# A change to a kernel

A Trainium2 kernel in Tile for eight cores. Each change is traced through the code before it is run; then its result is given, and at the end why.

## The inputs

From the reference program:

~~~python
kernel_name = 'mk_conv_seq_d1_conv_nhwc256_79adce'
def setup_float32(seed: int = 0):
    np.random.seed(seed)
    _w = jnp.asarray
    def _rec_inputs():
        import jax
        import jax.numpy as jnp
        _gk = jax.random.key(0)
        x = -0.0002928 + 1 * jax.random.normal(jax.random.fold_in(_gk, 1), (4, 64, 64, 256), jnp.float32)
        return x
    x = _rec_inputs()
    def _L0_conv_setup():
        import jax, jax.numpy as jnp
        import numpy as np
        key = jax.random.key(0)
        ks = jax.random.split(key, 8)
        B, W, H, C = (4, 64, 64, 256)
        C2 = C // 2
        s = 0.05
        x = jax.random.normal(ks[0], (B, W, H, C), dtype=jnp.float32)
        Wq = jax.random.normal(ks[1], (C, C2), dtype=jnp.float32) * s
        bq = jax.random.normal(ks[2], (C2,), dtype=jnp.float32) * s
        Wk = jax.random.normal(ks[3], (C, C2), dtype=jnp.float32) * s
        bk = jax.random.normal(ks[4], (C2,), dtype=jnp.float32) * s
        Wv = jax.random.normal(ks[5], (C, C), dtype=jnp.float32) * s
        bv = jax.random.normal(ks[6], (C,), dtype=jnp.float32) * s
        gamma = jnp.array([0.5], dtype=jnp.float32)
        return {'x': x, 'Wq': Wq, 'bq': bq, 'Wk': Wk, 'bk': bk, 'Wv': Wv, 'bv': bv, 'gamma': gamma}
    _L0_conv_all = _L0_conv_setup()
    _L0_conv_in = {k: v for k, v in _L0_conv_all.items() if k in ('Wq', 'bq', 'Wk', 'bk', 'Wv', 'bv', 'gamma', )}
    del _L0_conv_all
    return {
        "x": x,
        "L0_conv_Wq": _L0_conv_in["Wq"],
        "L0_conv_bq": _L0_conv_in["bq"],
        "L0_conv_Wk": _L0_conv_in["Wk"],
        "L0_conv_bk": _L0_conv_in["bk"],
        "L0_conv_Wv": _L0_conv_in["Wv"],
        "L0_conv_bv": _L0_conv_in["bv"],
        "L0_conv_gamma": _L0_conv_in["gamma"],
    }
def setup_inputs():
    return {k: jnp.asarray(v).astype(jnp.bfloat16) for k, v in setup_float32(0).items()}
~~~

## The kernel

This version passes the check below.

~~~python
from contextlib import ExitStack
from concourse import bass, masks, mybir
from concourse import replica_groups as RG
from concourse.libnrt import PhysicalAddress
F32 = mybir.dt.float32
I32 = mybir.dt.int32
BF16 = mybir.dt.bfloat16
ACTF = mybir.ActivationFunctionType
ALU = mybir.AluOpType
AX = mybir.AxisListType
ET = mybir.EngineType
CHUNKS = [(0, 512), (512, 512), (1024, 512), (1536, 256), (1792, 256)]
NP = 19
SUMLAG = 2.75
SPREAD = 3
S_MIN = 2.0**-80
S_MAX = 2.0**100
def input_shard_spec():
    return {"x": (("core_a", "core_b"), None, None, None)}
def _peer(arm, r):
    base = arm.logical - arm.logical % 8
    me = RG.logical_to_physical_core_id(arm.logical, arm.node_id_4)
    to = RG.logical_to_physical_core_id(base + r, arm.node_id_4)
    pa = PhysicalAddress.from_phys(to)
    mask = RG.get_dma_mask_from_physical(me, to)
    return dict(pid=pa.pnc, routing_id=arm.pa.rid, dma_engine_mask=mask)
def _n_engines(arm, src, dst):
    base = arm.logical - arm.logical % 8
    a = RG.logical_to_physical_core_id(base + src, arm.node_id_4)
    b = RG.logical_to_physical_core_id(base + dst, arm.node_id_4)
    return bin(RG.get_dma_mask_from_physical(a, b)).count("1")
def kernel(tc, ins, outs):
    nc = tc.nc
    x, out = ins["x"], outs[0]
    xf = x[:, :, :, :].flatten()
    nch = len(CHUNKS)
    h_v = nc.vector.partition_id() % 2
    slot_v = [h_v, 1 - h_v]
    h_a = nc.scalar.partition_id() % 2
    slot_a = [h_a, 1 - h_a]
    with (
        tc.sbuf_pool(name="const", bufs=1) as cp,
        tc.sbuf_pool(name="work", bufs=1) as wp,
        ExitStack() as main,
    ):
        ones = cp.tile([128, 512], BF16, name="ones")
        nc.vector.memset(ones[:], 1.0)
        one1 = cp.tile([1, 1], F32, name="one1")
        nc.vector.memset(one1[:], 1.0)
        ident = cp.tile([128, 128], BF16, name="ident")
        so = cp.tile([128, 2, 16, 128], BF16, name="so")
        xT = cp.tile([128, 2, 8, 2, 128], BF16, name="xT")
        xsrc = xf.rearrange("(c g k j e) -> c g k j e", c=128, g=2, k=2, j=8)
        xr = cp.tile([128, 2, 2, 1024], BF16, name="xr")
        xrsrc = xf.rearrange("(c g a k e) -> c g a k e", c=128, g=2, a=2, k=2)
        wqk = cp.tile([128, 2, 256], BF16, name="wqk")
        wv = cp.tile([128, 2, 256], BF16, name="wv")
        bqk = cp.tile([128, 256], BF16, name="bqk")
        bvt = cp.tile([128, 2], BF16, name="bvt")
        gam = cp.tile([128, 1], BF16, name="gam")
        gbv = cp.tile([128, 2], F32, name="gbv")
        gamf = cp.tile([128, 1], F32, name="gamf")
        tiny = cp.tile([128, 1], F32, name="tiny")
        with tc.high_priority():
            nc.gpsimd.dma_start(out=gam[:], in_=ins["L0_conv_gamma"][:].partition_broadcast(128))
            nc.gpsimd.dma_start(
                out=bvt[:], in_=ins["L0_conv_bv"][:].rearrange("(k p) -> p k", p=128), allow_slow_non_contiguous=True
            )
            masks.make_identity(nc, ident[:])
            nc.gpsimd.memset(tiny[:], 1e-35)
            nc.gpsimd.dma_start(out=bqk[:, 0:128], in_=ins["L0_conv_bq"][:].partition_broadcast(128))
        sh = cp.tile([128, 1], F32, name="sh")
        tl = cp.tile([1, 1], F32, name="tl")
        xn = cp.tile([128, 128], BF16, name="xn")
        for arm in tc.SwitchCoreId([ET.SP], n=128):
            k = arm.logical % 2
            for g in range(2):
                for j0 in range(0, 8, 4):
                    nc.sync.dma_start_transpose(
                        out=xT[:, g, j0 : j0 + 4].rearrange("p j k c -> p (j k) c"),
                        in_=xsrc[:, g, k, j0 : j0 + 4, :].rearrange("c j e -> c (j e)"),
                    )
            nc.sync.dma_start_transpose(out=xn[:], in_=xrsrc[:, 1, 1, k, 896:1024])
        def load_w(dst, name):
            nc.scalar.dma_start(out=dst, in_=ins[name][:, :].rearrange("(k p) d -> p k d", p=128))
        load_w(wqk[:, :, 128:256], "L0_conv_Wk")
        nc.scalar.dma_start(out=bqk[:, 128:256], in_=ins["L0_conv_bk"][:].partition_broadcast(128))
        load_w(wqk[:, :, 0:128], "L0_conv_Wq")
        load_w(wv[:], "L0_conv_Wv")
        nc.scalar.activation(out=tl[:], in_=one1[:], func=ACTF.Exp)
        Q = cp.tile([128, 16, 128], BF16, name="Q")
        Ks = cp.tile([128, 128], BF16, name="Ks")
        Ko, Kr = [cp.tile([128, 2, 8, 128], BF16, name=f"K{o}") for o in "or"]
        Vo, Vr = [cp.tile([128, 2, 4, 2, 256], BF16, name=f"V{o}") for o in "or"]
        wl = CHUNKS[-1][1]
        units = [(ci, 0, 2, 0, CHUNKS[ci][1]) for ci in range(nch - 2)]
        units += [(nch - 2, g, 1, 0, CHUNKS[-2][1]) for g in range(2)]
        units += [(nch - 1, 0, 1, 0, wl), (nch - 1, 1, 1, 0, 128), (nch - 1, 1, 1, 128, 64), (nch - 1, 1, 1, 192, 64)]
        part_w = [u[4] for u in units]
        part_w[-4:-2] = [128, 64]
        tail = len(units) - 5
        n_tail = sum(u[4] // w for u, w in zip(units[tail:], part_w[tail:]))
        recv = [cp.tile([128, 8, gn, cw], BF16, name=f"recv{i}") for i, (_, _, gn, _, cw) in enumerate(units)]
        lim = cp.tile([128, 16], F32, name="lim")
        flag = cp.tile([128, 16], BF16, name="flag")
        fall = cp.tile([128, 8, 16], BF16, name="fall")
        fint = cp.tile([128, 1], I32, name="fint")
        def kt(rho):
            return (Kr if rho // 8 % 2 else Ko)[:, rho // 16, rho % 8, :]
        def vt(rho):
            return (Vr if rho // 16 else Vo)[:, rho // 8 % 2, rho % 8 // 2, rho % 2, :]
        Qf = Q[:].rearrange("c j d -> c (j d)")
        ov = ovs = out[:, :, :, :].rearrange("b w h c -> b (w h c)").rearrange(
            "b (c g a k n) -> c b k g a n", c=128, g=2, a=2, k=2
        )
        with tc.collective(
            replica_groups=[list(range(8))],
            shared_outs=[Kr[:], Vr[:], fall[:]] + [t[:] for t in recv],
            sems=4 + len(units),
        ) as cc, tc.manual_schedule(engines={ET.PE, ET.DVE, ET.Activation}):
            early_t, early_p = ExitStack(), ExitStack()
            tp = early_t.enter_context(tc.psum_pool(name="early_t", bufs=4))
            qp = early_p.enter_context(tc.psum_pool(name="early_p", bufs=4, side="right"))
            def ps_t(shape, dt=F32):
                return tp.tile(shape, dt, name="t", tag="t", bufs=4)
            def ps_p(shape, dt=F32):
                return qp.tile(shape, dt, name="q", tag="q", bufs=4)
            def ps_e(shape, dt=F32):
                return pe.tile(shape, dt, name="e", tag="e", bufs=2)
            def ps_a(shape, dt=F32):
                return pa.tile(shape, dt, name="a", tag="a", bufs=2)
            warm = ps_t([128, 512])
            for i in range(6):
                nc.tensor.matmul(warm[:], lhsT=ones[:, 0:128], rhs=ones[:], start=True, stop=True)
            bb = bqk[:].rearrange("c (a d) -> c a d", a=2)
            def proj(ps, g, js, c0, c1):
                for i, j in enumerate(js):
                    for k in range(2):
                        nc.tensor.matmul(
                            ps[:, i, :],
                            lhsT=xT[:, g, j, k, :],
                            rhs=wqk[:, k, c0:c1],
                            start=k == 0,
                            stop=k == 1,
                        )
            def kput(ps, g, j0, nj):
                nc.vector.tensor_tensor(
                    out=Ko[:, bass.ds(slot_v[g], 1), j0 : j0 + nj, :].rearrange("c o j d -> c (o j) d"),
                    in0=ps,
                    in1=bb[:, 1:2, :].to_broadcast([128, nj, 128]),
                    op=ALU.add,
                )
            def qput(ps, g, q):
                i0 = g * 8 + 4 * q
                nc.vector.tensor_tensor(
                    out=Q[:, i0 : i0 + 4, :], in0=ps, in1=bb[:, 0:1, :].to_broadcast([128, 4, 128]), op=ALU.add
                )
            def qproj(g, q):
                ps = ps_a([128, 4, 128])
                proj(ps, g, range(4 * q, 4 * q + 4), 0, 128)
                qput(ps[:], g, q)
            vput = []
            def vproj(jp, e, dve=False, alloc=ps_a):
                ps = alloc([128, 2, 256])
                for jj in range(2):
                    for k in range(2):
                        nc.tensor.matmul(
                            ps[:, jj, :],
                            lhsT=wv[:, k, e * 128 : (e + 1) * 128],
                            rhs=xT[:, :, 2 * jp + jj, k, :],
                            start=k == 0,
                            stop=k == 1,
                        )
                jl = 2 * jp % 4
                dst = Vo[:, bass.ds((slot_v if dve else slot_a)[jp // 2], 1), jl : jl + 2, e, :].rearrange(
                    "p o j c -> p (o j) c"
                )
                if dve:
                    put = nc.vector.tensor_scalar(
                        out=dst, in0=ps[:], scalar1=gamf[:, 0:1], scalar2=gbv[:, e : e + 1],
                        op0=ALU.mult, op1=ALU.add,
                    )
                    if jp == 1:
                        tc.declare_no_dep(put.ins, vput[-1].ins, reason="the other half of d', whatever the slot")
                else:
                    put = nc.scalar.activation(
                        out=dst, in_=ps[:], func=ACTF.Identity, bias=gbv[:, e : e + 1], scale=gamf[:, 0:1]
                    )
                vput.append(put)
            def send_k():
                for arm in tc.SwitchCoreId([ET.Pool], n=128):
                    r = arm.logical % 8
                    for i in range(2):
                        cc.remote_dma(Kr[:, i], Ko[:, 1 - i], remote_sem=cc.sems[0], **_peer(arm, r ^ 1))
                    cc.wait_inc(cc.sems[0], 2 * _n_engines(arm, r ^ 1, r), acquire=[Kr[:]])
            def send_v():
                for arm in tc.SwitchCoreId([ET.Pool], n=128):
                    r = arm.logical % 8
                    for i in range(2):
                        cc.remote_dma(Vr[:, i], Vo[:, 1 - i], remote_sem=cc.sems[1], **_peer(arm, r ^ 1))
                    for a in range(2):
                        nc.gpsimd.dma_start(out=xr[:, :, a, :], in_=xrsrc[:, :, a, r % 2, :])
                    cc.wait_inc(cc.sems[1], 2 * _n_engines(arm, r ^ 1, r), acquire=[Vr[:]])
            mx = wp.tile([128, 1], BF16, name="mx")
            m1 = wp.tile([1, 1], BF16, name="m1")
            nshift = cp.tile([128, 1], F32, name="nshift")
            def kproj(g, q):
                ps = ps_p([128, 4, 128])
                proj(ps, g, range(4 * q, 4 * q + 4), 128, 256)
                kput(ps[:], g, 4 * q, 4)
                return ps
            nc.scalar.copy(out=gamf[:], in_=gam[:])
            nc.scalar.activation(out=gbv[:], in_=bvt[:], func=ACTF.Copy, scale=gamf[:, 0:1])
            psk = kproj(0, 0)
            psq = ps_p([128, 4, 128])
            proj(psq, 0, range(4), 0, 128)
            nc.vector.tensor_tensor(out=Ks[:], in0=psk[:, 0, :], in1=bb[:, 1, :], op=ALU.add)
            qput(psq[:], 0, 0)
            kproj(0, 1)
            psq = ps_p([128, 4, 128])
            proj(psq, 0, range(4, 8), 0, 128)
            pse = ps_t([128, 256])
            nc.tensor.matmul(pse[:], lhsT=Ks[:], rhs=Qf[:, 0:256], start=True, stop=True)
            nc.vector.reduce_max(out=mx[:], in_=pse[:], axis=AX.X)
            qput(psq[:], 0, 1)
            v00 = ps_t([128, 2, 256])
            psk = ps_p([128, 4, 128])
            proj(psk, 1, range(4), 128, 256)
            kput(psk[:], 1, 0, 4)
            vproj(0, 0, alloc=lambda shape: v00)
            vproj(0, 1, alloc=ps_t)
            psm = ps_t([1, 128], BF16)
            nc.tensor.transpose(out=psm[:], in_=mx[:], identity=ident[:])
            nc.vector.reduce_max(out=m1[:], in_=psm[:], axis=AX.X)
            psk = ps_p([128, 4, 128])
            proj(psk, 1, range(4, 8), 128, 256)
            kput(psk[:], 1, 4, 4)
            send_k()
            psb = ps_t([128, 1])
            vproj(1, 0, alloc=ps_p)
            nc.tensor.matmul(psb[:], lhsT=ones[0:1, 0:128], rhs=m1[:], start=True, stop=True)
            nc.vector.tensor_scalar(out=sh[:], in0=psb[:], scalar1=-2.0, scalar2=80.0, op0=ALU.mult, op1=ALU.add)
            nc.vector.tensor_scalar(out=nshift[:], in0=psb[:], scalar1=-1.0, scalar2=16.0, op0=ALU.mult, op1=ALU.add)
            nc.vector.tensor_tensor(out=nshift[:], in0=nshift[:], in1=sh[:], op=ALU.min)
            vproj(1, 1, True, alloc=ps_p)
            early_t.close()
            pe = main.enter_context(tc.psum_pool(name="pe", bufs=2))
            fill = [
                lambda: None,
                lambda: (vproj(2, 0, True), qproj(1, 0)),
                lambda: vproj(2, 1, True),
                lambda: vproj(3, 0, True),
                lambda: (vproj(3, 1, True), send_v()),
                lambda: qproj(1, 1),
            ]
            steps = []
            for ci, (n0, w) in enumerate(CHUNKS):
                T = 1024 // w
                for t in range(0, 32, T):
                    steps.append((ci, n0, w, T, t))
            P, acc, acs, pair, rinv = {}, {}, {}, {}, {}
            sfin = {}
            todo = []
            def emit_e(i):
                ci, n0, w, T, t = steps[i]
                ps = ps_e([128, T, w])
                for u in range(T):
                    nc.tensor.matmul(ps[:, u, :], lhsT=kt(t + u), rhs=Qf[:, n0 : n0 + w], start=True, stop=True)
                p = wp.tile([128, T, w], BF16, name="p", tag="p", bufs=NP)
                nc.scalar.activation(out=p[:], in_=ps[:], func=ACTF.Exp, bias=nshift[:, 0:1], scale=1.0)
                P[i] = p
                if t // T % 2:
                    todo.append((i + (4 if i < 12 else 0), i))
            def fold(cur, m, w, dt):
                while m > 1:
                    m //= 2
                    nxt = wp.tile([128, m, w], dt, name="part", tag=f"part{m}{dt}", bufs=1)
                    nc.vector.tensor_tensor(out=nxt[:], in0=cur[:, 0:m, :], in1=cur[:, m : 2 * m, :], op=ALU.add)
                    cur = nxt
                return cur
            def emit_adds(i):
                ci, n0, w, T, t = steps[i]
                j = t // T
                p = P[i]
                pr = wp.tile([128, T, w], BF16, name="pr", tag="pr", bufs=2)
                nc.vector.tensor_tensor(out=pr[:], in0=P[i - 1][:], in1=p[:], op=ALU.add)
                if j == 1:
                    pair[ci] = pr
                    return
                if j == 3:
                    acs[ci] = wp.tile([128, T, w], F32, name="acs", tag="acs", bufs=2)
                src = pair[ci] if j == 3 else acs[ci]
                if ci == nch - 1 and t + T >= 32 - 2 * T:
                    if t + T < 32:
                        nc.vector.tensor_tensor(out=acs[ci][:], in0=src[:], in1=pr[:], op=ALU.add)
                        early = fold(acs[ci], T, w, F32)
                        acs[ci] = early
                    else:
                        late = fold(pr, T, w, BF16)
                        sb = wp.tile([128, 1, w], BF16, name="fold", tag="fold1", bufs=2)
                        nc.vector.tensor_tensor(out=sb[:], in0=src[:], in1=late[:], op=ALU.add)
                        sfin[i + 4] = (ci, sb, w)
                    return
                nc.vector.tensor_tensor(out=acs[ci][:], in0=src[:], in1=pr[:], op=ALU.add)
                if t + T == 32:
                    cur, m = acs[ci], T
                    while m > 1:
                        m //= 2
                        nxt = wp.tile([128, m, w], BF16 if m == 1 else F32, name="fold", tag=f"fold{m}", bufs=2)
                        nc.vector.tensor_tensor(out=nxt[:], in0=cur[:, 0:m, :], in1=cur[:, m : 2 * m, :], op=ALU.add)
                        cur = nxt
                    sfin[i + (4 if ci < SPREAD else 3)] = (ci, cur, w)
            def emit_sum(ci, sb, w):
                ps = ps_e([128, 2, 512])
                nb, b0 = w // 128, CHUNKS[ci][0] // 128
                for b in range(nb):
                    nc.tensor.matmul(
                        ps[:, 1, b : b + 1], lhsT=sb[:, 0, b * 128 : (b + 1) * 128], rhs=ones[:, 0:1],
                        start=True, stop=True,
                    )
                sums = lim[:, b0 : b0 + nb]
                if ci < SPREAD or ci == nch - 1:
                    nc.vector.tensor_scalar(out=sums, in0=ps[:, 1, 0:nb], scalar1=1e-35, scalar2=None, op0=ALU.add)
                else:
                    nc.scalar.activation(out=sums, in_=ps[:, 1, 0:nb], func=ACTF.Identity, bias=tiny[:, 0:1])
                col = wp.tile([128, nb], F32, name="col")
                nc.vector.reciprocal(out=col[:], in_=sums)
                if ci < SPREAD:
                    r = wp.tile([128, w], F32, name="rinv", tag="rinv", bufs=2)
                    rinv[ci] = [r[:, b * 128 : (b + 1) * 128] for b in range(nb)], r
                    row = nc.dram_tensor(f"row{ci}", [w], F32)
                    nc.gpsimd.dma_start(
                        out=row[:].rearrange("(b p) -> p b", p=128), in_=col[:], allow_slow_non_contiguous=True
                    )
                    nc.gpsimd.dma_start(out=r[:], in_=row[:].partition_broadcast(128))
                    return
                hl = []
                for b in range(nb):
                    hi = wp.tile([128, 128], BF16, name="hi", tag="hi", bufs=4)
                    nc.vector.tensor_scalar(
                        out=hi[:], in0=ident[:], scalar1=col[:, b : b + 1], scalar2=None, op0=ALU.mult
                    )
                    hl.append(hi)
                for b in range(nb):
                    lo = wp.tile([128, 128], BF16, name="lo", tag="lo", bufs=4)
                    nc.vector.scalar_tensor_tensor(
                        out=lo[:], in0=ident[:], scalar=col[:, b : b + 1], in1=hl[b][:],
                        op0=ALU.mult, op1=ALU.subtract,
                    )
                    hl[b] = hl[b], lo
                spread.append((i + 2, ci, hl))
            seed = [wp.tile([128, 64], BF16, name=f"seed{i}") for i in range(2)]
            def make_seed():
                nc.vector.tensor_scalar(
                    out=seed[0][:], in0=ident[:, 64:128], scalar1=lim[:, 15:16], scalar2=None, op0=ALU.mult
                )
                nc.vector.scalar_tensor_tensor(
                    out=seed[1][:], in0=ident[:, 64:128], scalar=lim[:, 15:16], in1=seed[0][:],
                    op0=ALU.mult, op1=ALU.subtract,
                )
            spread = []
            def emit_spread(bs):
                _, ci, hl = spread[0]
                if bs[0] == 0:
                    spread_ps.append(ps_e([128, 2, 512]))
                    n_r = 1 if len(bs) > 1 else 2
                    rs = [wp.tile([128, 256 // n_r], F32, name="rinv1", tag=f"rinv{n_r}", bufs=n_r) for _ in range(n_r)]
                    rinv[ci] = [rs[b if n_r > 1 else 0][:, 0 if n_r > 1 else b * 128 :][:, 0:128] for b in range(2)], rs[0]
                ps = spread_ps[-1]
                for b in bs:
                    hi, lo = hl[b]
                    nc.tensor.matmul(ps[:, b, 0:128], lhsT=ones[:, 0:128], rhs=hi[:], start=True, stop=False)
                    nc.tensor.matmul(ps[:, b, 0:128], lhsT=ones[:, 0:128], rhs=lo[:], start=False, stop=True)
                if len(bs) > 1:
                    nc.scalar.copy(out=rinv[ci][1][:].rearrange("p (b n) -> p b n", b=2), in_=ps[:, :, 0:128])
                else:
                    nc.scalar.copy(out=rinv[ci][0][bs[0]], in_=ps[:, bs[0], 0:128])
                    ready.append(True)
                if bs[-1] == 1:
                    spread.pop()
            spread_ps = []
            ready, held = [], []
            def make_flag():
                ok = wp.tile([128, 2, 16], F32, name="ok")
                nc.vector.tensor_scalar(out=ok[:, 0, :], in0=lim[:], scalar1=S_MIN, scalar2=None, op0=ALU.is_ge)
                nc.vector.tensor_scalar(out=ok[:, 1, :], in0=lim[:], scalar1=S_MAX, scalar2=None, op0=ALU.is_le)
                okm = wp.tile([128, 1], F32, name="okm")
                nc.vector.tensor_reduce(out=okm[:], in_=ok[:], axis=AX.XY, op=ALU.min)
                nc.vector.tensor_scalar(
                    out=flag[:], in0=okm[:].to_broadcast([128, 16]), scalar1=0.5, scalar2=None, op0=ALU.is_lt
                )
            def send_flag():
                sem = cc.sems[2 + len(units)]
                cc.remote_dma_broadcast_einops(fall[:], flag[:], remote_sem=sem, repeat="R p f -> S p R f")
                cc.wait_inc(sem, 16, acquire=[fall[:]])
            def put_scaled(ui, ps, c0, w):
                ci, g0, gn, u0, _ = units[ui]
                o = wp.tile([128, gn, w], F32, name="o", tag="o", bufs=2)
                blocks, whole = rinv[ci]
                scale = whole if w > 128 else blocks[c0 // 128][:, c0 % 128 :]
                seeded = ui == len(units) - 1
                nc.vector.tensor_tensor(
                    out=recv[ui][:, 0] if seeded else o[:], in0=ps,
                    in1=scale[:, 0:w].unsqueeze(1).to_broadcast([128, gn, w]),
                    op=ALU.mult,
                )
                return None if seeded else o
            def put_sum(ui, o, c0, w):
                ci, g0, gn, u0, _ = units[ui]
                n0 = CHUNKS[ci][0] + c0
                a0, nn = n0 // 1024, n0 % 1024
                eng = nc.gpsimd if ui == tail else nc.vector
                eng.tensor_tensor(
                    out=recv[ui][:, 0, :, c0 - u0 : c0 - u0 + w], in0=o[:],
                    in1=xr[:, g0 : g0 + gn, a0, nn : nn + w], op=ALU.add,
                )
            def finish_part(ui, ps, c0, w):
                scaled = put_scaled(ui, ps, c0, w)
                send_part(ui, scaled, c0, w)
            def send_part(ui, scaled, c0, w):
                ci, g0, gn, u0, uw = units[ui]
                rc = recv[ui]
                n0 = CHUNKS[ci][0] + u0
                a0, nn = n0 // 1024, n0 % 1024
                if scaled is not None:
                    put_sum(ui, scaled, c0, w)
                parts = uw // w
                last = c0 + w == u0 + uw
                final = ci == nch - 1
                for arm in tc.SwitchCoreId([ET.Pool] + [ET.SP] * last + [ET.Activation] * (final and last), n=128):
                    r = arm.logical % 8
                    if r != 0:
                        src, dst = rc[:, 0, :, c0 - u0 : c0 - u0 + w], rc[:, r, :, c0 - u0 : c0 - u0 + w]
                        if ui >= tail:
                            done = cc.sems[3 + len(units)]
                            cc.remote_dma(dst, src, remote_sem=cc.sems[2 + ui], local_sem=done, **_peer(arm, 0))
                            if ui == len(units) - 1:
                                cc.wait_inc(
                                    done, n_tail * _n_engines(arm, r, 0), block_collective=True,
                                    acquire_for_writing=[t[:, 0] for t in recv[tail:]],
                                )
                        else:
                            cc.remote_dma(dst, src, remote_sem=cc.sems[2 + ui], **_peer(arm, 0))
                    elif last:
                        cc.wait_inc(
                            cc.sems[2 + ui],
                            parts * sum(_n_engines(arm, s, 0) for s in range(1, 8)),
                            acquire=[rc[:, 1:8]],
                        )
                        for g in range(gn):
                            for k in range(2):
                                eng = nc.scalar if final and k else nc.sync
                                eng.dma_start(
                                    out=ov[:, :, k, g0 + g, a0, nn : nn + uw],
                                    in_=rc[:, :, g, :].rearrange("c (b k) n -> c b k n", k=2)[:, :, k, :],
                                )
            def finish(*part):
                if units[part[0]][0] == nch - 1 and not ready:
                    held.append(part)
                else:
                    finish_part(*part)
            av = []
            for ui, (ci, g0, gn, c0, cw) in enumerate(units):
                pw = part_w[ui]
                for c in range(c0, c0 + cw, pw):
                    av += [(i, ui, c, pw) for i, s in enumerate(steps) if s[0] == ci]
            def emit_av(a):
                i, ui, c0, cw = av[a]
                ci, g0, gn, u0, uw = units[ui]
                T, t = steps[i][3], steps[i][4]
                seeded = ui == len(units) - 1
                if t == 0:
                    acc[ui] = ps_e([128, 2, 512]) if c0 > u0 else ps_a([128, 2, 512])
                    for k in range(2 * seeded):
                        nc.tensor.matmul(
                            acc[ui][:, 0, 0:cw], lhsT=xn[:], rhs=seed[k][:], start=k == 0, stop=False
                        )
                for u in range(T):
                    for g in range(g0, g0 + gn):
                        nc.tensor.matmul(
                            acc[ui][:, g - g0, 0:cw],
                            lhsT=vt(t + u)[:, g * 128 : (g + 1) * 128],
                            rhs=P[i][:, u, c0 : c0 + cw],
                            start=(t + u == 0 and not seeded),
                            stop=(t + u == 31),
                        )
                if t + T == 32:
                    finish(ui, acc[ui][:, 0:gn, 0:cw], c0, cw)
            n = len(steps)
            a = done = 0
            def advance(to):
                nonlocal a, done
                while a < len(av) and done < to:
                    done += units[av[a][1]][2] * av[a][3] / (2 * CHUNKS[units[av[a][1]][0]][1])
                    emit_av(a)
                    a += 1
            for i in range(n):
                emit_e(i)
                if i in sfin:
                    emit_sum(*sfin.pop(i))
                if i == 1:
                    early_p.close()
                    pa = main.enter_context(tc.psum_pool(name="pa", bufs=2, side="right"))
                if i < len(fill):
                    fill[i]()
                while todo and todo[0][0] <= i:
                    emit_adds(todo.pop(0)[1])
                lag = 5 if i < 12 else 6 if i < 22 else 7 if i < 32 else 8 if i < 42 else 9 if i < 58 else 8.5
                if spread and i >= spread[0][0]:
                    emit_spread([0, 1])
                advance(i + 1 - lag)
            advance(n - 9 + SUMLAG)
            emit_sum(*sfin.popitem()[1])
            make_flag()
            advance(n - 5)
            emit_spread([0])
            for part in held:
                finish_part(*part)
            advance(n - 4.5)
            emit_spread([1])
            make_seed()
            advance(n - 4)
            send_flag()
            advance(n)
            fm = wp.tile([128, 1], BF16, name="fm")
            nc.vector.tensor_reduce(out=fm[:], in_=fall[:], axis=AX.XY, op=ALU.max)
            psf = ps_e([1, 1])
            nc.tensor.matmul(psf[:], lhsT=fm[:], rhs=ones[:, 0:1], start=True, stop=True)
            nc.vector.tensor_scalar(out=fint[0:1, :], in0=psf[:], scalar1=0.5, scalar2=None, op0=ALU.is_gt)
        redo = nc.values_load(
            fint[0:1, 0:1], min_val=0, max_val=1, skip_runtime_bounds_check_because="a comparison's 0 or 1"
        )
        with tc.If(redo > 0):
            every = nc.dram_tensor("every", [8, 128, 2, 2048], BF16)
            xv = xr[:].rearrange("c g a (i d) -> c g (a i) d", d=128)
            with tc.For_i(0, 16, 1) as i:
                qd = wp.tile([128, 128], BF16, name="qd")
                nc.vector.tensor_copy(out=qd[:], in_=Q[:, bass.ds(i, 1), :].rearrange("c o d -> c (o d)"))
                mxs = wp.tile([128, 4], F32, name="mxs")
                sums = wp.tile([128, 4], F32, name="sums")
                nmax = wp.tile([128, 1], F32, name="nmax")
                tot = wp.tile([128, 1], F32, name="tot")
                pn = [wp.tile([128, 1024], BF16, name="p", tag="p", bufs=NP) for _ in range(4)]
                def energies(k):
                    ps = pe.tile([128, 2, 512], F32, name="e", tag="e", bufs=2)
                    for u in range(2):
                        kh = (Kr if k % 2 else Ko)[:, k // 2, 4 * u : 4 * u + 4, :].rearrange("c j d -> c (j d)")
                        nc.tensor.matmul(ps[:, u, :], lhsT=qd[:], rhs=kh, start=True, stop=True)
                    return ps
                for k in range(4):
                    nc.vector.tensor_reduce(out=mxs[:, k : k + 1], in_=energies(k)[:], axis=AX.XY, op=ALU.max)
                nc.vector.tensor_reduce(out=tot[:], in_=mxs[:], axis=AX.X, op=ALU.max)
                nc.vector.tensor_scalar(out=nmax[:], in0=tot[:], scalar1=-1.0, scalar2=None, op0=ALU.mult)
                for k in range(4):
                    nc.scalar.activation(
                        out=pn[k][:], in_=energies(k)[:].rearrange("p u m -> p (u m)"), func=ACTF.Exp,
                        bias=nmax[:, 0:1], scale=1.0, accum_out=sums[:, k : k + 1],
                    )
                rs = wp.tile([128, 1], F32, name="rs")
                nc.vector.tensor_reduce(out=tot[:], in_=sums[:], axis=AX.X, op=ALU.add)
                nc.vector.reciprocal(out=rs[:], in_=tot[:])
                for k in range(4):
                    nc.vector.tensor_scalar(
                        out=pn[k][:], in0=pn[k][:], scalar1=rs[:, 0:1], scalar2=None, op0=ALU.mult
                    )
                av = pa.tile([128, 2, 512], F32, name="a", tag="a", bufs=2)
                for k in range(4):
                    tp = pe.tile([128, 8, 128], BF16, name="e", tag="e", bufs=2)
                    for u in range(8):
                        nc.tensor.transpose(out=tp[:, u, :], in_=pn[k][:, u * 128 : (u + 1) * 128], identity=ident[:])
                    pt = wp.tile([128, 8, 128], BF16, name="p", tag="p", bufs=NP)
                    nc.scalar.copy(out=pt[:], in_=tp[:])
                    for u in range(8):
                        rho = 8 * k + u
                        for g in range(2):
                            nc.tensor.matmul(
                                av[:, g, 0:128],
                                lhsT=vt(rho)[:, g * 128 : (g + 1) * 128],
                                rhs=pt[:, u, :],
                                start=rho == 0,
                                stop=rho == 31,
                            )
                nc.vector.tensor_tensor(
                    out=so[:, :, bass.ds(i, 1), :].rearrange("c g o d -> c g (o d)"),
                    in0=av[:, :, 0:128],
                    in1=xv[:, :, bass.ds(i, 1), :].rearrange("c g o d -> c g (o d)"),
                    op=ALU.add,
                )
            sf = so.rearrange("c g i d -> c g (i d)")
            with tc.collective(replica_groups=[list(range(8))], shared_outs=[every[:]], sems=1) as c2:
                c2.remote_dma_broadcast_einops(
                    every[:], sf, remote_sem=c2.sems[0], repeat="R c g n -> S R c g n"
                )
                c2.wait_inc(c2.sems[0], 16, acquire=[every[:]])
            ea = every[:].rearrange("r c g (a n) -> r c g a n", a=2)
            for r in range(8):
                for g in range(2):
                    nc.gpsimd.dma_start(
                        out=ovs[:, r // 2, r % 2, g, :, :], in_=ea[r, :, g, :, :]
                    )
~~~

## The check

Each version is built for the chip and then run in the instruction-level simulator with its race detector on. The run must end, and the outputs must be finite and agree with the reference within bounds. A version can fail by a data race, a semaphore race, a deadlock, NaN or inf, wrong values, a read of memory that it has not written, or a refusal by the build. The simulator fills memory that was never written with NaN and refuses most reads of bytes that still belong to an earlier tile. Tile gives a tile its slot at its first write; tiles of one tag take their slots in the order in which the code first writes them, while other ready work may be reordered; a deadlock over slots is found when the kernel is built.

## Change 1, to the kernel above

~~~diff
--- before.py
+++ after.py
@@ -95,11 +95,11 @@
         wl = CHUNKS[-1][1]
         units = [(ci, 0, 2, 0, CHUNKS[ci][1]) for ci in range(nch - 2)]
         units += [(nch - 2, g, 1, 0, CHUNKS[-2][1]) for g in range(2)]
-        units += [(nch - 1, 0, 1, 0, wl), (nch - 1, 1, 1, 0, 128), (nch - 1, 1, 1, 128, 64), (nch - 1, 1, 1, 192, 64)]
-        part_w = [u[4] for u in units]
-        part_w[-4:-2] = [128, 64]
-        tail = len(units) - 5
-        n_tail = sum(u[4] // w for u, w in zip(units[tail:], part_w[tail:]))
+        units += [(nch - 1, 0, 1, 0, wl)] + [(nch - 1, 1, 1, c, 64) for c in range(0, wl, 64)]
+        parts = [[u[4]] for u in units]
+        parts[-5] = [128, 64, 64]
+        tail = len(units) - 6
+        n_tail = sum(len(p) for p in parts[tail:])
         recv = [cp.tile([128, 8, gn, cw], BF16, name=f"recv{i}") for i, (_, _, gn, _, cw) in enumerate(units)]
         lim = cp.tile([128, 16], F32, name="lim")
         flag = cp.tile([128, 16], BF16, name="flag")
@@ -424,7 +424,6 @@
                 a0, nn = n0 // 1024, n0 % 1024
                 if scaled is not None:
                     put_sum(ui, scaled, c0, w)
-                parts = uw // w
                 last = c0 + w == u0 + uw
                 final = ci == nch - 1
                 for arm in tc.SwitchCoreId([ET.Pool] + [ET.SP] * last + [ET.Activation] * (final and last), n=128):
@@ -444,7 +443,7 @@
                     elif last:
                         cc.wait_inc(
                             cc.sems[2 + ui],
-                            parts * sum(_n_engines(arm, s, 0) for s in range(1, 8)),
+                            len(parts[ui]) * sum(_n_engines(arm, s, 0) for s in range(1, 8)),
                             acquire=[rc[:, 1:8]],
                         )
                         for g in range(gn):
@@ -455,22 +454,27 @@
                                     in_=rc[:, :, g, :].rearrange("c (b k) n -> c b k n", k=2)[:, :, k, :],
                                 )
             def finish(*part):
-                if units[part[0]][0] == nch - 1 and not ready:
+                if units[part[0]][0] == nch - 1 and len(ready) <= part[2] // 128:
                     held.append(part)
                 else:
                     finish_part(*part)
             av = []
             for ui, (ci, g0, gn, c0, cw) in enumerate(units):
-                pw = part_w[ui]
-                for c in range(c0, c0 + cw, pw):
+                c = c0
+                for pw in parts[ui]:
                     av += [(i, ui, c, pw) for i, s in enumerate(steps) if s[0] == ci]
+                    c += pw
             def emit_av(a):
                 i, ui, c0, cw = av[a]
                 ci, g0, gn, u0, uw = units[ui]
                 T, t = steps[i][3], steps[i][4]
                 seeded = ui == len(units) - 1
+                bank = int(c0 > u0 + parts[ui][0])
                 if t == 0:
-                    acc[ui] = ps_e([128, 2, 512]) if c0 > u0 else ps_a([128, 2, 512])
+                    if c0 == u0:
+                        acc[ui] = ps_a([128, 2, 512])
+                    elif c0 == u0 + parts[ui][0]:
+                        acc[ui] = ps_e([128, 2, 512])
                     for k in range(2 * seeded):
                         nc.tensor.matmul(
                             acc[ui][:, 0, 0:cw], lhsT=xn[:], rhs=seed[k][:], start=k == 0, stop=False
@@ -478,14 +482,14 @@
                 for u in range(T):
                     for g in range(g0, g0 + gn):
                         nc.tensor.matmul(
-                            acc[ui][:, g - g0, 0:cw],
+                            acc[ui][:, g - g0 + bank, 0:cw],
                             lhsT=vt(t + u)[:, g * 128 : (g + 1) * 128],
                             rhs=P[i][:, u, c0 : c0 + cw],
                             start=(t + u == 0 and not seeded),
                             stop=(t + u == 31),
                         )
                 if t + T == 32:
-                    finish(ui, acc[ui][:, 0:gn, 0:cw], c0, cw)
+                    finish(ui, acc[ui][:, bank : bank + gn, 0:cw], c0, cw)
             n = len(steps)
             a = done = 0
             def advance(to):
@@ -514,12 +518,13 @@
             make_flag()
             advance(n - 5)
             emit_spread([0])
-            for part in held:
-                finish_part(*part)
+            finish_part(*held.pop(0))
             advance(n - 4.5)
             emit_spread([1])
+            while held:
+                finish_part(*held.pop(0))
+            advance(n - 4)
             make_seed()
-            advance(n - 4)
             send_flag()
             advance(n)
             fm = wp.tile([128, 1], BF16, name="fm")
~~~

### Trace

1. Inventory of the diff.
- Units: the g=1 half of the last chunk becomes four 64-wide units. `part_w` becomes the list `parts`, with `parts[-5] = [128, 64, 64]`. `tail`, `n_tail`, the `recv` tiles and the semaphore count follow.
- `send_part`: the local `parts` goes, and the wait multiplies by `len(parts[ui])`.
- `finish`: the hold test compares `len(ready)` with `part[2] // 128`.
- The `av` builder walks unequal parts.
- `emit_av`: `bank` selects half of a two-bank PSUM tile, and a third part allocates nothing.
- Tail: held parts are released one after spread 0 and the rest after spread 1. `make_seed` moves after `advance(n - 4)`.

2. Unit numbers. Units 0 to 2 are chunks 0 to 2, and 3 and 4 are chunk 3. Unit 5 is (4,0,1,0,256), and 6 to 9 are g=1 at columns 0, 64, 128 and 192. There are 10 units. `parts[-5]` is index 5, the 256-wide unit, and 128+64+64 = 256. `tail` = 10-6 = 4, as before (9-5). `n_tail` = 1+3+4 = 8.

3. Space. The old g=1 `recv` tiles were 2048+1024+1024 bytes per partition, and the new ones are 4×1024, so the total is unchanged. `sems=4 + len(units)` gives 14. The highest index used is `3 + len(units)` = 13, so the indices fit.

4. Does the progress arithmetic still reach the same points? There are 16×3+8×2 = 64 steps, and chunk 4 starts at `done` = 56. Unit 5 part 0 adds 128/512 = 0.25 per step and ends at 58. Each 64-wide part adds 0.125 and takes one unit of progress: part 1 ends at 59, part 2 at 60, and units 6 to 9 at 61 to 64. All increments are exact binary fractions.

5. Holding.
- `advance(57.75)` stops after seven of part 0's eight steps.
- `advance(59)` completes part 0 (c0=0, `0 <= 0`, held) and part 1 (c0=128, `0 <= 1`, held).
- `emit_spread([0])` appends to `ready`, and `held.pop(0)` takes part 0, which needs only `blocks[0]`. The list is not empty there.
- `advance(59.5)` runs four steps of part 2, and none finishes.
- `emit_spread([1])` writes block 1. The while loop then finishes part 1, which reads `blocks[1][:, 0:]`.
- `advance(60)` completes part 2 with `len(ready)` 2 against 1, so it goes straight through with `blocks[1][:, 64:]`.
No scale is read before its `nc.scalar.copy`, and nothing stays in `held`.

6. PSUM of unit 5. Part 0 gets a `ps_a` tile at c0 == u0. Part 1 at c0 = 128 == `u0 + parts[ui][0]` gets a `ps_e` tile, with `bank` = int(128 > 128) = 0. Part 2 at 192 gets `bank` = 1 and keeps `acc[5]`. The tile is [128, 2, 512] fp32, two 2 KiB banks. Could part 2's `start=True` wipe part 1 while it is still held? The Trainium skill's PSUM page says first_mm clears bits, not data, and only in the bank holding the output. Part 1 is a closed group in bank 0 and part 2 writes bank 1, so the held sum survives.

7. Does VectorE reading part 1 collide with TensorE? Its read covers bank 0 of that tile. TensorE's work around then is in bank 1 of it, or in spread bank 1 of another tile. `finish` slices `bank : bank + gn`, 1:2 for part 2, which matches the written [128,1,64]. For the other units c0 equals u0, so `bank` is 0 and the old addressing remains.

8. Slots of tag "e" (two). The late order is the energy tile of step 63, the sum tile, unit 5's part tile, the spread tile, and `psf`. The part tile takes step 63's released slot, and its exp is already issued. The spread tile takes the sum tile's slot, whose VectorE reader is earlier in order. `psf` needs one of the two, and all their readers come before it. Does any first write depend on a reader placed later? The part tile lives from about 58 to 60 and no other "e" tile than the spread is first written in that window, so two slots suffice.

9. Slots of tag "a" (two). Unit 5 part 0 stays until its pop after spread 0. Unit 6's tile is first written only past `done` = 60, when part 0's read has been issued. Unit 7 rotates behind part 0's read, and units 8 and 9 behind reads issued by the direct `finish` of units 6 and 7. No cycle appears.

10. Semaphores. On core 0, unit 5's wait is 3 × the sum over senders. Each sender issues parts 0, 1 and 2, three DMAs on `cc.sems[7]`. `last` holds only at 192+64 = 256, the third in issue order. Units 6 to 9 wait for one part each. The `done` semaphore gets 1+3+1+1+1+1 = 8 transfers, equal to `n_tail`, and its wait is at `ui` = 9, after the last send. No intermediate threshold is shared.

11. Cross-core order. Core 0's unit 5 wait precedes `send_flag` on Pool, and it did before as well, since `advance(n - 4)` came first. Peers issue their unit 5 parts before their own `send_flag` and need no flag from core 0 for them, which rules out a circular wait here.

12. Data slices. `put_sum` for unit 7: n0 = 1792+64, a0 = 1, nn = 832, destination column 0, width 64. Output rows use u0 = 64 and the same nn. Unit 6 and unit 8 scales are `blocks[0][:, 0:]` and `blocks[1][:, 0:]`, and unit 7's is `blocks[0][:, 64:]`. Each is cut to 64 columns.

13. Seed. `seeded` now means unit 9 at 192, the same columns (1984 to 2047) as the old last unit, so `ident[:, 64:128]`, `lim[:, 15:16]` and `xn` still match. `make_seed` at `done` = 60 comes before the first seed matmul at 63. `lim` was written by the last `emit_sum`. VectorE's wait on part 2 refers to matmuls earlier in TensorE order, so moving the seed behind it makes no loop.

14. Tag "o" keeps two slots and a VectorE sum follows each scale for units past `tail`, so each slot is freed in order. `parts` inside `send_part` is now the outer list and nothing local shadows it.

15. Weighing. Every count, slot and slice closes. The riskiest new access is part 2 accumulating in the second bank of the tile whose first bank is held, and `bank = int(c0 > u0 + parts[ui][0])` with the matching `finish` slice closes it. What remains is builder behaviour with one more shared tile and semaphore. The forecast is a pass.

Verdict before the run: it passes the check (chance of passing: 88 in 100).

### Result

The version passed the check.

## Why change 1 passed

A near version read memory that it had not written, or went out of bounds:

~~~text
concourse.bass_interp.WorkerFailure: Worker process crashed during simulation: 1 (exit code 1), 2 (exit code 1), 3 (exit code 1), 4 (exit code 1), 5 (exit code 1), 6 (exit code 1), 7 (exit code 1), 8 (exit code 1)
Worker 1 raised RuntimeError: Attempt to read data for sbuf tensor rinv1_3782 (id: 184) accessed memory that's uninitialized
(The other workers' errors are in this exception's `raised`, and on stderr.)
~~~

From that version to this one:

~~~diff
--- before.py
+++ after.py
@@ -455,5 +455,5 @@
                                 )
             def finish(*part):
-                if units[part[0]][0] == nch - 1 and not ready:
+                if units[part[0]][0] == nch - 1 and len(ready) <= part[2] // 128:
                     held.append(part)
                 else:
@@ -519,8 +519,9 @@
             advance(n - 5)
             emit_spread([0])
-            for part in held:
-                finish_part(*part)
+            finish_part(*held.pop(0))
             advance(n - 4.5)
             emit_spread([1])
+            while held:
+                finish_part(*held.pop(0))
             advance(n - 4)
             make_seed()
~~~

The easiest break is unit 5's second part (c0 = 128, width 64). `put_scaled` multiplies it by `blocks[c0 // 128]`, which is block 1, and only `emit_spread([1])` fills that block. `advance(n - 5)` reaches progress 59, where both part 0 (ends at 58) and part 1 (ends at 59) have finished while `ready` is empty, so both are held. The passing version pops one part after `emit_spread([0])`. The `while held:` loop releases the other only after `emit_spread([1])`, so `nc.scalar.copy(out=rinv[ci][0][bs[0]], ...)` has written block 1 before it is read.

The near version ran `for part in held: finish_part(*part)` straight after `emit_spread([0])`. Part 1 then read a block with no earlier write. The message names an uninitialised `rinv1` tile. Both blocks carry that name; `emit_spread([0])` had already filled block 0, so by the code the unwritten tile is block 1, and the split release is what removes the fault.

The changed test `len(ready) <= part[2] // 128` states the same need, one filled block per 128 columns. On this schedule it gives the same answers as `not ready` (0 entries for parts 0 and 1, 2 for part 2), so the split release decides. The rule, write before read, comes from the code and the message.

On a chip. No chip run of this version is shown, and a pass in the simulator leaves that open.

The trace in hindsight. The forecast was right. Step 5 decided it: it places part 1's release after `emit_spread([1])`, and its numbers 57.75, 59, 59.5 and 60 recount correctly.

Step 11 is false in "Core 0's unit 5 wait precedes `send_flag` on Pool": that `cc.wait_inc` has no `block_collective=True`, so it executes nothing on Pool itself, and core 0's later uses of `rc[:, 1:8]` wait for its count.

Step 14 is false in "a VectorE sum follows each scale for units past `tail`": unit 9 gets None from `put_scaled`, which writes `recv[ui][:, 0]`, so no sum follows and its `o` is never written.

The result settles step 15's doubt about builder behaviour. Step 15 put the bank choice first, whereas the near run failed on the release order closed in step 5.

To carry over. When a deferred unit of work is split into smaller parts, list which parts are held at each release point and check that the scale block each one indexes has been written by then, not just the first block.
